# Transformer block: cosine attention, then softmax-gated mixture of expert MLPs

A Trainium2 kernel in raw Bass, and a series of changes to it. Each change is traced through the code, then its result is given.

The attention phase walks over 16 images in a software pipeline: while the 64 score units of one image run, small "jobs" prepare the next image and finish the previous one. PE writes each job's output into one of two banks of `ps_m` and raises `s_job`; the scalar engine takes the kinds in `ON_SCALAR` and raises `s_job_act`, and the vector engine takes the others and raises `s_job_done`. `count`, `jobs_before` and `wait_taken` turn the static job list into semaphore values, also for images given by a loop variable. The MLP phase then reads the tokens back from DRAM in blocks of 512, splits weights and activations into high and low fp16 parts, runs four gated experts and stores the result. All engines are ordered by explicit semaphores.

## The inputs

The reference program's inputs, by name, type and shape:

~~~text
x: float32 [16, 192, 32, 32]
L0_conv_temperature: float32 [8, 1, 1]
L0_conv_qkv_w: float32 [576, 192]
L0_conv_qkv_b: float32 [576]
L0_conv_proj_w: float32 [192, 192]
L0_conv_proj_b: float32 [192]
L0_ffn_gate_w: float32 [192, 4]
L0_ffn_gate_b: float32 [4]
L0_ffn_w1: float32 [4, 192, 768]
L0_ffn_b1: float32 [4, 768]
L0_ffn_w2: float32 [4, 768, 192]
L0_ffn_b2: float32 [4, 192]
~~~

## The kernel

This version passes the check below. Parts that the changes do not touch are left out, as marked.

~~~python
from contextlib import ExitStack
import concourse.bass as bass
from concourse import mybir
F32 = mybir.dt.float32
F16 = mybir.dt.float16
I32 = mybir.dt.int32
ALU = mybir.AluOpType
ACT = mybir.ActivationFunctionType
AX = mybir.AxisListType
B, C, NTOK = 16, 192, 1024
NH, HD = 8, 24
P = 128
HC = C // 2
NT = NTOK // P
HALF = 512
QKV = 3 * C
QCOLS = QKV // 2
NE, HID = 4, 4 * C
NK = HID // P
WSCALE = 64.0
EXP_RANGE = 60.0
KROWS = 4 * HD
GH = NH // 2
UNITS = NH * NT
PRING = 8
QRING = 2
LN1_EPS, LN2_EPS, NORM_EPS = 1e-6, 1e-5, 1e-12
MAGIC = 1597463007.0
PRODUCTS = [(0, 0, P), (1, 1, P), (2, 2, P), (0, 3, P), (1, 4, 64)]
class Steps:
    def __init__(self, eng, sem, base=0):
        self.eng, self.sem, self.base, self.n = eng, sem, base, 0
    def mark(self, ins):
        ins.then_inc(self.sem, 1)
        self.n += 1
        return self.n
    def wait(self, n):
        self.eng.wait_ge(self.sem, self.base + n)
    def now(self, ins):
        self.wait(self.mark(ins))
def rsqrt(eng, steps, v, y, t, part):
    if part == 0:
        rsqrt_guess(eng, steps, v, y, t)
    steps.now(eng.scalar_tensor_tensor(t, y, -0.5, y, ALU.mult, ALU.mult))
    steps.now(eng.tensor_tensor(t, t, v, ALU.mult))
    steps.now(eng.scalar_tensor_tensor(y, t, 1.5, y, ALU.add, ALU.mult))
def rsqrt_guess(eng, steps, v, y, t):
    steps.now(eng.tensor_scalar(t.bitcast(I32), v.bitcast(I32), 1, None, ALU.logical_shift_right))
    steps.now(eng.tensor_scalar(y.bitcast(I32), t.bitcast(I32), -1.0, MAGIC, ALU.mult, ALU.add))
def mean_and_var(eng, steps, stats, mean, var, t, eps, done=None):
    steps.mark(eng.tensor_tensor(mean, stats[:, :, 1], stats[:, :, 4], ALU.add))
    steps.mark(eng.tensor_tensor(t, stats[:, :, 1], stats[:, :, 4], ALU.subtract))
# ... lines 53 to 55 left out
    steps.now(eng.tensor_scalar(var, var, 1.0 / C, eps, ALU.mult, ALU.add))
    steps.now(eng.tensor_tensor(t, t, t, ALU.mult))
    last = eng.tensor_tensor(var, var, t, ALU.add)
    if done is None:
        steps.now(last)
    else:
        last.then_inc(done, 1)
def post_order():
    out = []
    for r in range(NT + 2):
        out += [(k, r - lag) for lag, k in enumerate("abc") if 0 <= r - lag < NT]
    return out
ROUND0, ROUND = 13, 5
POST_SLOTS = [(1, 3, 4), (1, 3, 4)] + [(3, 4)] * (NT - 1)
def unit_jobs():
    post = iter(post_order())
    jobs = {u: [("x", u)] for u in range(NT)}
    jobs.update({u: [next(post)] for u in range(NT, ROUND0 - 1)})
    jobs[ROUND0 - 1] = [("n", 0)]
    for r in range(NT + 2):
        u = ROUND0 + ROUND * r
        jobs.update({u + v: [] for v in range(ROUND)})
        if r < NT:
            jobs[u].append(("u", r))
            jobs[u + 1].append(("v", r))
        if r >= 2:
            jobs[u].append(("q", r - 2))
            jobs[u + 2].append(("k", r - 2))
        if r + 1 < NT:
            jobs[u + 2].append(("n", r + 1))
        for v in POST_SLOTS[r] if r <= NT else ():
            jobs[u + v].append(next(post))
    assert next(post, None) is None and jobs[ROUND0 + ROUND * (NT + 1) + 2][-1] == ("k", NT - 1)
    return jobs
JOBS = unit_jobs()
ON_SCALAR = "qkn"
PRE_STEPS = 63
POST_STEPS = 8
def has_pre(img):
    return not isinstance(img, int) or img + 1 < B
def has_post(img):
    return not isinstance(img, int) or img >= 1
def jobs_at(img, u):
    return [(k, t) for k, t in JOBS.get(u, []) if (has_post(img) if k in "abc" else has_pre(img))]
def jobs_of(img):
    return [j for u in range(UNITS) for j in jobs_at(img, u)]
def count(jobs, scalar=None):
    return sum(scalar is None or (k in ON_SCALAR) == scalar for k, _ in jobs)
def jobs_before(img, scalar=None):
    if isinstance(img, int) and img <= 1 or isinstance(img, int) and img == B:
        return sum(count(jobs_of(i), scalar) for i in range(-1, img))
    return jobs_before(1, scalar) + count(jobs_of(2), scalar) * (img - 1)
def attention_phase(nc, ctx, x, temp, qkv_w, qkv_b, proj_w, proj_b, x1_tokens):
    def sb(name, shape, dt=F32):
        return ctx.enter_context(nc.sbuf_tensor(name, shape, dt))
    def sem(name):
        return ctx.enter_context(nc.semaphore(name))
    x_img = x.rearrange("b (k c) h w -> b c k (h w)", k=2)
    x1_img = x1_tokens.rearrange("(b t p) c -> b p t c", p=P, t=NT)
    ident = sb("ident", [P, P])
    ident16 = sb("ident16", [P, P], F16)
    w_qkv = sb("w_qkv", [P, 5, QKV], F16)
    w_proj = sb("w_proj", [HC, 2, C])
    bias_qkv = sb("bias_qkv", [P, QKV])
    bias_proj = sb("bias_proj", [P, C])
    temps = sb("temps", [P, NH])
    shift = sb("shift", [P, 2, NH])
    x_in = sb("x_in", [HC, 2, NTOK])
    x_tok = sb("x_tok", [P, NT, C])
# ... lines 125 to 151 left out
    ps_s = ctx.enter_context(nc.psum_tensor("ps_s", [P, 2, 2, HALF], F32))
    ps_o = ctx.enter_context(nc.psum_tensor("ps_o", [P, 2, HALF], F32))
    ps_m = ctx.enter_context(nc.psum_tensor("ps_m", [P, 2, HALF], F32))
# ... lines 155 to 162 left out
    with nc.Block() as block:
        @block.sync
        def _(sp):
            wv = qkv_w.rearrange("(j r) c -> r j c", r=HC)
            sp.dma_start(w_src[:, :, 0:C], wv).then_inc(s_wload, 16)
            sp.dma_start(w_src[:, :, C:2 * C], wv).then_inc(s_wload, 16)
            sp.dma_start(p_src, proj_w.rearrange("(j r) c -> r j c", r=HC)).then_inc(s_wload, 16)
            sp.dma_start(bias_qkv[:, :], qkv_b.rearrange("(a n) -> a n", a=1).to_broadcast([P, QKV])).then_inc(s_bload, 16)
            sp.dma_start(bias_proj[:, :], proj_b.rearrange("(a n) -> a n", a=1).to_broadcast([P, C])).then_inc(s_bload, 16)
            sp.dma_start(temps[:, :], temp.rearrange("h a b -> (a b) h").to_broadcast([P, NH])).then_inc(s_bload, 16)
        @block.gpsimd
        def _(pool):
            pool.memset(ident[:, :], 0.0).then_inc(s_zero, 1)
            pool.memset(ident16[:, :], 0.0).then_inc(s_zero, 1)
            pool.wait_ge(s_zero, 2)
            for m in (ident, ident16):
                pool.affine_select(out=m[:, :], in_=m[:, :], compare_op=ALU.not_equal, fill=1.0, base=0,
                                   pattern=[[-1, P]], channel_multiplier=1).then_inc(s_const, 1)
            own = Steps(pool, s_const, 2)
            own.now(pool.memset(v_aug[:, :, :, :, HD:HD + 1], 1.0))
            own.now(pool.memset(v_aug[:, :, :, :, HD + 1:32], 0.0))
            pool.memset(x1[:, 0, 0:1], 0.0).then_inc(s_x1_free, 16)
        @block.tensor
        def _(pe):
            pe.wait_ge(s_const, 1)
            pe.wait_ge(s_wload, 48)
            n = 0
            for s, lo in ((0, 0), (1, P), (2, 64)):
                for j in range(6):
                    if n >= 2:
                        pe.wait_ge(s_wt_free, n - 1)
                    pe.transpose(ps_m[:, n % 2, 0:HC], w_src[:, j, lo:lo + P], ident[0:HC, 0:HC]).then_inc(s_wt, 1)
                    n += 1
            for k in range(2):
                for j in range(2):
                    pe.wait_ge(s_wt_free, n - 1)
                    pe.transpose(ps_m[0:HC, n % 2, 0:HC], p_src[:, j, k * HC:(k + 1) * HC],
                                 ident[0:HC, 0:HC]).then_inc(s_wt, 1)
                    n += 1
        @block.vector
        def _(dve):
            st = Steps(dve, s_setup)
            n = 0
            for s in range(3):
                for j in range(6):
                    dve.wait_ge(s_wt, n + 1)
                    dve.tensor_scalar(w_f32[:, s, j * HC:(j + 1) * HC], ps_m[:, n % 2, 0:HC], WSCALE, None,
                                      ALU.mult).then_inc(s_wt_free, 1)
                    n += 1
            for k in range(2):
                for j in range(2):
                    dve.wait_ge(s_wt, n + 1)
                    dve.tensor_copy(w_proj[:, k, j * HC:(j + 1) * HC],
                                    ps_m[0:HC, n % 2, 0:HC]).then_inc(s_wt_free, 1)
                    n += 1
            dve.wait_ge(s_wt_free, n)
            st.now(dve.tensor_copy(w_qkv[:, 0:3, :], w_f32))
            st.now(dve.tensor_tensor(w_qkv[:, 3, :], w_f32[:, 0, :], w_qkv[:, 0, :], ALU.subtract))
            st.now(dve.tensor_tensor(w_qkv[0:64, 4, :], w_f32[0:64, 1, :], w_qkv[0:64, 1, :], ALU.subtract))
            dve.wait_ge(s_bload, 48)
            st.now(dve.memset(minus_half[:, :], -0.5))
            st.now(dve.tensor_scalar(shift[:, 0, :], temps[:, :], -1.0, None, ALU.mult))
            st.now(dve.tensor_tensor(shift[:, 1, :], shift[:, 0, :], temps[:, :], ALU.max))
            st.now(dve.tensor_scalar(shift[:, 0, :], shift[:, 1, :], -EXP_RANGE, 0.0, ALU.add, ALU.max))
            st.now(dve.tensor_scalar(shift[:, 1, :], shift[:, 0, :], -1.0, None, ALU.mult))
    s_x = sem("s_x")
    s_job = sem("s_job")
    s_job_done = sem("s_job_done")
    s_job_act = sem("s_job_act")
    s_xn = sem("s_xn")
# ... lines 233 to 244 left out
    def wait_taken(eng, img, job):
        n = job if isinstance(job, int) else jobs_of(img).index(job)
        if n < 0:
            img, n = img - 1, n + len(jobs_of(img - 1))
        scalar = jobs_of(img)[n][0] in ON_SCALAR
        eng.wait_ge(s_job_act if scalar else s_job_done,
                    jobs_before(img, scalar) + count(jobs_of(img)[:n + 1], scalar))
    def sp_image(sp, img):
        if not isinstance(img, int) or img + 2 < B:
            sp.wait_ge(s_job, jobs_before(img) + jobs_of(img).index(("x", NT - 1)) + 1)
            nxt = img + 2 if isinstance(img, int) else (img + 2) % B
            sp.dma_start(x_in[:, :, :], x_img[nxt]).then_inc(s_x, 16)
        if has_post(img):
            wait_taken(sp, img, ("c", NT - 1))
            sp.dma_start(x1_img[img - 1], x1[:, :, :]).then_inc(s_x1_free, 16)
    def scores(pe, img, par, u):
        g, m, j = u // (UNITS // 2), u % (UNITS // 2) // GH, u % GH
        h = g * GH + j
        if u == 0:
            wait_taken(pe, img, -1)
        if not (isinstance(img, int) and UNITS * img + u < 2):
            pe.wait_ge(s_probs, UNITS * img + (u - 1))
        for f in range(2):
            mm = pe.matmul(ps_s[:, u % 2, f, :], stacks[:, par, 1, h, m * P:(m + 1) * P],
                           stacks[:, par, 0, h, f * HALF:(f + 1) * HALF], start=True, stop=True)
        mm.then_inc(s_scores, 1)
    def pv(pe, img, par, k):
        p, f = k // 2, k % 2
        g, m = p // (UNITS // 4), p % (UNITS // 4) // 2
        if f == 0:
            pe.wait_ge(s_probs, UNITS * img + 2 * p + 2)
        if p % (UNITS // 4) == 0 and not (isinstance(img, int) and img == 0 and g == 0):
            pe.wait_ge(s_o, 4 * img + 2 * g + f - 1)
        for u in (2 * p, 2 * p + 1):
            j = u % GH
            mm = pe.matmul(ps_o[32 * j:32 * j + 32, f, :], v_aug[:, par, m, g * GH + j, :],
                           probs[:, u % PRING, f * HALF:(f + 1) * HALF], start=(m == 0), stop=(m == NT - 1))
        mm.then_inc(s_pv, 1)
    def products(pe, out, slot, cols):
        for i, (c, w, rows) in enumerate(PRODUCTS):
            mm = pe.matmul(out, xn_t[0:rows, slot, c, :], w_qkv[0:rows, w, cols], start=(i == 0), stop=(i == 4))
        return mm
    def pe_job(pe, img, par, n, job):
        kind, t = job
        bank = ps_m[:, n % 2, :]
        if not (isinstance(img, int) and img == -1 and n < 2):
            wait_taken(pe, img, n - 2)
        tile = slice(t * P, (t + 1) * P)
        npre = NT * (img + 1)
        if kind == "x":
            if t == 0:
                pe.wait_ge(s_x, 16 * (img + 2))
            for k in range(2):
                mm = pe.transpose(bank[:, k * HC:(k + 1) * HC], x_in[:, k, tile], ident[0:HC, 0:HC])
        elif kind == "n":
            pe.wait_ge(s_xn, npre + t + 1)
# ... lines 301 to 321 left out
        elif kind == "b":
            wait_taken(pe, img, ("a", t))
            for k in range(2):
                mm = pe.transpose(bank[0:HC, k * P:(k + 1) * P], o_norm[:, t % 2, k * HC:(k + 1) * HC], ident[:, :])
        else:
            wait_taken(pe, img, ("b", t))
            for k in range(2):
                mm = pe.matmul(bank[:, 0:C], o_t[:, t % 2, k, :], w_proj[:, k, :], start=(k == 0), stop=(k == 1))
        mm.then_inc(s_job, 1)
    def pe_image(pe, img, par, attend=True):
        n = 0
        for u in range(UNITS):
            if attend:
                scores(pe, img, par, u)
            if u >= 3 and attend:
                pv(pe, img, par, u - 3)
            elif u < 3 and has_post(img):
                pv(pe, img - 1, 1 - par, UNITS - 3 + u)
            for job in jobs_at(img, u):
                pe_job(pe, img, par, n, job)
                n += 1
    def act_image(act, img, par, attend=True):
        n = 0
        for u in range(UNITS):
            if attend:
                act.wait_ge(s_scores, UNITS * img + u + 1)
                if not (isinstance(img, int) and UNITS * img + u < PRING):
                    act.wait_ge(s_pv, UNITS * img + 2 * ((u - PRING) // 2) + 2)
                h = u // (UNITS // 2) * GH + u % GH
                act.activation(probs[:, u % PRING, :], ps_s[:, u % 2, :, :].rearrange("p f n -> p (f n)"),
                               ACT.Exp, bias=shift[:, 1, h:h + 1], scale=temps[:, h:h + 1]).then_inc(s_probs, 1)
            for kind, t in jobs_at(img, u):
                if kind in ON_SCALAR:
                    act.wait_ge(s_job, jobs_before(img) + n + 1)
                if kind == "n":
                    act.activation(xn_t[:, t % 2, :, :].rearrange("p k n -> p (k n)"),
                                   ps_m[:, n % 2, :].bitcast(F16)[:, 0:3 * P], ACT.Copy).then_inc(s_job_act, 1)
                elif kind in "qk":
                    act.activation(stacks[:, 1 - par, "qk".index(kind), :, t * P:(t + 1) * P],
                                   ps_m[:, n % 2, :].bitcast(F16)[0:KROWS, :].rearrange("p (h n) -> p h n", h=NH),
                                   ACT.Copy).then_inc(s_job_act, 1)
                n += 1
    def take_o(dve, img, par, g, f):
        dve.wait_ge(s_pv, UNITS * img + UNITS // 2 * (g + 1) - 1 + f)
        dve.tensor_copy(o_sb[:, par, g, f * HALF:(f + 1) * HALF], ps_o[:, f, :]).then_inc(s_o, 1)
    def dve_job(dve, img, par, n, job, pre, post):
        kind, t = job
        done = jobs_before(img, False) + count(jobs_of(img)[:n], False)
        bank = ps_m[:, n % 2, :]
        dve.wait_ge(s_job, jobs_before(img) + n + 1)
        if not (isinstance(img, int) and img == -1 and n == 0):
            dve.wait_ge(s_job_done, done)
        nxt = 1 - par
        if kind == "x":
            if t == 0 and not (isinstance(img, int) and img == -1):
                dve.wait_ge(s_res, img + 1)
            dve.bn_stats(stats[:, t, :], bank[:, 0:C])
            dve.tensor_copy(x_tok[:, t, :], bank[:, 0:C]).then_inc(s_job_done, 1)
        elif kind == "u":
            dve.scalar_tensor_tensor(qk[:, t, :, :].rearrange("p h d -> p (h d)")[:, 0:QCOLS], bank[:, 0:QCOLS],
                                     1.0 / WSCALE, bias_qkv[:, 0:QCOLS], ALU.mult, ALU.add).then_inc(s_job_done, 1)
        elif kind == "v":
            dve.scalar_tensor_tensor(v_aug[:, nxt, t, :, 0:HD], bank[:, HC:HC + C].rearrange("p (h d) -> p h d", d=HD),
                                     1.0 / WSCALE, bias_qkv[:, 2 * C:QKV].rearrange("p (h d) -> p h d", d=HD),
                                     ALU.mult, ALU.add)
            dve.scalar_tensor_tensor(qk[:, t, :, :].rearrange("p h d -> p (h d)")[:, QCOLS:2 * C], bank[:, 0:HC],
                                     1.0 / WSCALE, bias_qkv[:, QCOLS:2 * C], ALU.mult, ALU.add).then_inc(s_job_done, 1)
        elif kind == "a":
            o = bank[:, 0:2 * P].rearrange("p (h d) -> p h d", d=32)
            post.now(dve.reciprocal(o_rec[:, :], o[:, :, HD]))
            dve.tensor_tensor(o_norm[:, t % 2, :].rearrange("p (h d) -> p h d", d=HD), o[:, :, 0:HD],
                              o_rec[:, :].unsqueeze(2).to_broadcast([P, NH, HD]), ALU.mult).then_inc(s_job_done, 1)
        elif kind == "b":
            dve.tensor_copy(o_t[:, t % 2, :, :].rearrange("p k n -> p (k n)"),
                            bank[0:HC, 0:2 * P]).then_inc(s_job_done, 1)
        else:
            if t == 0:
                dve.wait_ge(s_x1_free, 16 * img)
                if not has_pre(img):
                    dve.wait_ge(s_res, img)
            dve.tensor_tensor(x1[:, t, :], bank[:, 0:C], x_res[:, nxt, t, :], ALU.add).then_inc(s_job_done, 1)
    def split_rows(dve, img, t, pre):
        if t == 0:
            dve.wait_ge(s_rstd, img + 2)
        else:
            dve.wait_ge(s_xn, NT * (img + 1) + t)
        if t >= 2:
            wait_taken(dve, img, ("n", t - 2))
        pre.now(dve.tensor_scalar(xn[:, :], x_tok[:, t, :], mean[:, t:t + 1], rstd[:, t:t + 1],
                                  ALU.subtract, ALU.mult))
        pre.now(dve.tensor_copy(xn_split[:, t % 2, 0:C], xn[:, :]))
        dve.tensor_tensor(xn_split[:, t % 2, C:2 * C], xn[:, :], xn_split[:, t % 2, 0:C],
                          ALU.subtract).then_inc(s_xn, 1)
    def head_norms(dve, img, t, pre):
        wait_taken(dve, img, ("v", t))
        if not (isinstance(img, int) and img == -1 and t == 0):
            dve.wait_ge(s_sumsq, NT * (img + 1) + t)
        pre.now(dve.tensor_tensor(qk_sq[:, :, :], qk[:, t, :, :], qk[:, t, :, :], ALU.mult))
        dve.tensor_reduce(sumsq[:, t, :], qk_sq[:, :, :], AX.X, ALU.add).then_inc(s_sumsq, 1)
    def split_heads(dve, img, t, pre, part):
        q2, k2 = (qk[:, t, NH * i:NH * (i + 1), :].unsqueeze(2).to_broadcast([P, NH, 2, HD]) for i in range(2))
        qs, ks = (qk_split[:, t % QRING, NH * i:NH * (i + 1), :, :] for i in range(2))
        if part == 0:
            dve.wait_ge(s_inv, NT * (img + 1) + t + 1)
# ... lines 426 to 434 left out
        else:
            dve.tensor_tensor(ks[:, :, 2:4, :], k2, ks[:, :, 0:2, :], ALU.subtract).then_inc(s_qk, 1)
    def pool_image(pool, img, par):
        pool.wait_ge(s_var, img + 2)
        pool.tensor_tensor(rstd[:, :], var[:, :], minus_half[:, 0:NT], ALU.pow).then_inc(s_rstd, 1)
        for t in range(NT):
            pool.wait_ge(s_sumsq, NT * (img + 1) + t + 1)
            pool.tensor_tensor(inv_norm[:, t, :], sumsq[:, t, :], minus_half[:, :], ALU.pow).then_inc(s_inv, 1)
        if has_post(img):
            wait_taken(pool, img, ("c", NT - 1))
        else:
            wait_taken(pool, img, ("x", NT - 1))
        pool.tensor_tensor(x_res[:, 1 - par, :, :], x_tok[:, :, :],
                           bias_proj[:, :].unsqueeze(1).to_broadcast([P, NT, C]), ALU.add).then_inc(s_res, 1)
# ... lines 449 to 484 left out
        def _(sp):
            sp.dma_start(x_in[:, :, :], x_img[0]).then_inc(s_x, 16)
            sp_image(sp, -1)
            sp_image(sp, 0)
            with sp.Fori(0, B // 2 - 1) as i:
                for k in range(2):
                    sp_image(sp, i * 2 + 1 + k)
            sp_image(sp, B - 1)
            sp_image(sp, B)
            sp.wait_ge(s_x1_free, 16 * (B + 1))
        @block.tensor
        def _(pe):
            pe_image(pe, -1, 1, attend=False)
            pe_image(pe, 0, 0)
            with pe.Fori(0, B // 2 - 1) as i:
                for k in range(2):
                    pe_image(pe, i * 2 + 1 + k, 1 - k)
            pe_image(pe, B - 1, 1)
            pe_image(pe, B, 0, attend=False)
        @block.scalar
        def _(act):
            act_image(act, -1, 1, attend=False)
            act_image(act, 0, 0)
            with act.Fori(0, B // 2 - 1) as i:
                for k in range(2):
                    act_image(act, i * 2 + 1 + k, 1 - k)
            act_image(act, B - 1, 1)
        @block.gpsimd
        def _(pool):
            pool_image(pool, -1, 1)
            pool_image(pool, 0, 0)
            with pool.Fori(0, B // 2 - 1) as i:
                for k in range(2):
                    pool_image(pool, i * 2 + 1 + k, 1 - k)
        @block.vector
        def _(dve):
            dve_image(dve, -1, 1, attend=False)
            dve_image(dve, 0, 0)
            with dve.Fori(0, B // 2 - 1) as i:
                for k in range(2):
                    dve_image(dve, i * 2 + 1 + k, 1 - k)
            dve_image(dve, B - 1, 1)
            dve_image(dve, B, 0, attend=False)
BT = 4
BTOK = BT * P
NBLK = B * NTOK // BTOK
STEPS = NE * NK
LAG = 2
HBUF, HSPLIT = 3, 4
MLP_PRE_STEPS = 59
SPLIT_STEPS = 3
F_AT, N_AT, G_AT = 4, 11, 15
EXP_AT, GATE_AT = 16, 17
def mlp_jobs_at(blk, n):
    post = not isinstance(blk, int) or blk >= 1
    pre = not isinstance(blk, int) or blk + 1 < NBLK
    jobs = []
    if post and F_AT <= n < F_AT + BT:
        jobs.append(("f", n - F_AT))
    if pre and N_AT <= n < N_AT + BT:
        jobs.append(("n", n - N_AT))
    if pre and n == G_AT:
        jobs.append(("g", 0))
    return jobs
def mlp_job_base(blk):
    if isinstance(blk, int) and blk <= 0:
        return (BT + 1) * (blk + 1)
    if isinstance(blk, int) and blk == NBLK:
        return mlp_job_base(blk - 1) + BT
    return 2 * (BT + 1) + (2 * BT + 1) * (blk - 1)
def mlp_phase(nc, ctx, x1_tokens, gate_w, gate_b, w1, b1, w2, b2, out):
    def sb(name, shape, dt=F32):
        return ctx.enter_context(nc.sbuf_tensor(name, shape, dt))
    def sem(name):
        return ctx.enter_context(nc.semaphore(name))
# ... lines 560 to 597 left out
    ps_h = ctx.enter_context(nc.psum_tensor("ps_h", [P, HBUF, BTOK], F32))
    ps_y = ctx.enter_context(nc.psum_tensor("ps_y", [P, 2, 2, 512], F32))
    ps_j = ctx.enter_context(nc.psum_tensor("ps_j", [P, 512], F32))
# ... lines 601 to 606 left out
    s_out = sem("m_out")
    def weight_parts(e):
        a, b = stage1[:, e % 2, :, :], stage2[:, e % 2, :, :]
        return [(a[:, 0, :], w1_sb[:, e, 0, :], w1_sb[:, e, 3, :]),
                (a[0:64, 1, :], w1_sb[0:64, e, 1, :], w1_sb[0:64, e, 4, :]),
                (b, w2_sb[:, e, 0, :, :], w2_sb[:, e, 1, :, :])]
    gate_parts = [(stage_g[:, 0, :], wg_sb[:, 0, :], wg_sb[:, 3, :]),
                  (stage_g[0:64, 1, :], wg_sb[0:64, 1, :], wg_sb[0:64, 4, :])]
    with nc.Block() as block:
        @block.sync
        def _(sp):
            for e in range(NE):
                if e >= 2:
                    sp.wait_ge(s_setup, SPLIT_STEPS * (e - 1))
                for s, (lo, hi, at) in enumerate(((0, P, 0), (P, C, 0), (64, C, 0))):
                    sp.dma_start(stage1[at:at + hi - lo, e % 2, s, :], w1[e, lo:hi, :]).then_inc(s_wl[e % 2], 16)
                sp.dma_start(stage1[64:P, e % 2, 1, :], w1[e, 0:64, :]).then_inc(s_wl[e % 2], 16)
                sp.dma_start(stage2[:, e % 2, :, :], w2[e].rearrange("(k p) c -> p k c", p=P)).then_inc(s_wl[e % 2], 16)
        @block.scalar
        def _(act):
            for s, (lo, hi) in enumerate(((0, P), (P, C), (64, C))):
                act.dma_start(stage_g[0:hi - lo, s, :], gate_w[lo:hi, :]).then_inc(s_bl, 16)
            act.dma_start(stage_g[64:P, 1, :], gate_w[0:64, :]).then_inc(s_bl, 16)
            act.dma_start(stage_b[:, :], b1.rearrange("e (k p) -> (e k) p", p=P)).then_inc(s_bl, 16)
            act.dma_start(bias2[:, :, :], b2.rearrange("(a e) c -> a e c", a=1).to_broadcast([P, NE, C])).then_inc(s_bl, 16)
            act.dma_start(bias_g[:, :], gate_b.rearrange("(a e) -> a e", a=1).to_broadcast([P, NE])).then_inc(s_bl, 16)
            for e in range(NE):
                act.wait_ge(s_wl[e % 2], 80 * (e // 2 + 1))
                act.activation(w1_sb[:, e, 0:3, :], stage1[:, e % 2, :, :], ACT.Copy, scale=WSCALE)
                act.activation(w2_sb[:, e, 0, :, :], stage2[:, e % 2, :, :], ACT.Copy, scale=WSCALE).then_inc(s_hi, 1)
            act.wait_ge(s_bl, 16 * 7)
            act.activation(wg_sb[:, 0:3, :], stage_g[:, :, :], ACT.Copy, scale=WSCALE).then_inc(s_hi, 1)
        @block.gpsimd
        def _(pool):
            pool.memset(ident[:, :], 0.0).then_inc(s_zero, 1)
            pool.memset(ident16[:, :], 0.0).then_inc(s_zero, 1)
            pool.memset(lower[:, :, :], 0.0).then_inc(s_zero, 1)
            pool.wait_ge(s_zero, 3)
            for m in (ident, ident16):
                pool.affine_select(out=m[:, :], in_=m[:, :], compare_op=ALU.not_equal, fill=1.0, base=0,
                                   pattern=[[-1, P]], channel_multiplier=1).then_inc(s_const, 1)
            own = Steps(pool, s_const, 2)
            for i in range(1, NE):
                own.now(pool.memset(lower[:, i, 0:i], 1.0))
            pool.memset(y_out[:, 0, 0:1], 0.0).then_inc(s_out, 16)
        @block.tensor
        def _(pe):
            pe.wait_ge(s_const, 1)
            pe.wait_ge(s_bl, 16 * 7)
            pe.transpose(ps_j[:, 0:NE * NK], stage_b[:, :], ident[0:NE * NK, 0:NE * NK]).then_inc(s_b1, 1)
        @block.vector
        def _(dve):
            st = Steps(dve, s_setup)
            for e in range(NE):
                dve.wait_ge(s_hi, e + 1)
                for a, hi, lo in weight_parts(e):
                    st.mark(dve.scalar_tensor_tensor(lo, a, WSCALE, hi, ALU.mult, ALU.subtract))
            dve.wait_ge(s_hi, NE + 1)
            for a, hi, lo in gate_parts:
                st.mark(dve.scalar_tensor_tensor(lo, a, WSCALE, hi, ALU.mult, ALU.subtract))
            dve.wait_ge(s_b1, 1)
            dve.tensor_copy(bias1[:, :], ps_j[:, 0:NE * NK])
    s_x1 = sem("m_x1")
    s_job = sem("m_job")
    s_job_done = sem("m_job_done")
    s_xn = sem("m_xn")
    s_w1 = sem("m_h")
    s_gelu = sem("m_gelu")
    s_h = sem("m_hsplit")
    s_w2 = sem("m_y")
    s_acc = sem("m_acc")
    s_logit = sem("m_logit")
    s_exp = sem("m_exp")
    s_acc0 = sem("m_acc0")
    s_pre = sem("m_pre")
    s_own = sem("m_own")
    def first(blk):
        return isinstance(blk, int) and blk == -1
    def sp_block(sp, blk, img, half):
        if not isinstance(blk, int) or blk >= 1:
            sp.wait_ge(s_job_done, mlp_job_base(blk) + BT)
            sp.dma_start(out_img[img][:, :, half * BTOK:(half + 1) * BTOK], y_out[:, :, :]).then_inc(s_out, 16)
        if not isinstance(blk, int) or blk + 2 < NBLK:
            nxt = blk + 2 if isinstance(blk, int) else (blk + 2) % NBLK
            sp.wait_ge(s_acc0, blk + 2)
            sp.dma_start(x1_in[:, :, :], x1_blk[nxt]).then_inc(s_x1, 16)
    def first_product(pe, blk, par, n):
        e, k = n // NK, n % NK
        if n == 0:
            pe.wait_ge(s_job_done, mlp_job_base(blk))
        if not (isinstance(blk, int) and STEPS * blk + n < HBUF):
            pe.wait_ge(s_gelu, STEPS * blk + n - HBUF + 1)
        for i, (c, w, rows) in enumerate(PRODUCTS):
            mm = pe.matmul(ps_h[:, n % HBUF, :], w1_sb[0:rows, e, w, k * P:(k + 1) * P], xn_t[0:rows, par, c, :],
                           start=(i == 0), stop=(i == 4))
        mm.then_inc(s_w1, 1)
# ... lines 703 to 715 left out
    def pe_mlp_job(pe, blk, par, base, j, job):
        kind, t = job
        if not (first(blk) and j == 0):
            pe.wait_ge(s_job_done, base + j)
        if kind == "f":
            if t == 0:
# ... lines 722 to 736 left out
    def pe_block(pe, blk, par, main=True):
        base, j = mlp_job_base(blk), 0
        for n in range(STEPS):
            if main:
                first_product(pe, blk, par, n)
            if n >= LAG and main:
                second_product(pe, blk, n - LAG)
            elif n < LAG and (not isinstance(blk, int) or blk >= 1):
                second_product(pe, blk - 1, STEPS - LAG + n)
            for job in mlp_jobs_at(blk, n):
                pe_mlp_job(pe, blk, par, base, j, job)
                j += 1
    def act_block(act, blk, main=True):
        for n in range(STEPS):
            if main:
                act.wait_ge(s_w1, STEPS * blk + n + 1)
                if not (isinstance(blk, int) and STEPS * blk + n < HSPLIT):
                    act.wait_ge(s_w2, STEPS * blk + n - HSPLIT + 1)
                act.activation(h_split[:, n % HSPLIT, 0, :], ps_h[:, n % HBUF, :], ACT.Gelu, bias=bias1[:, n:n + 1],
                               scale=1.0 / WSCALE)
                if not (isinstance(blk, int) and STEPS * blk + n < HBUF):
                    act.wait_ge(s_h, STEPS * blk + n - HBUF + 1)
                act.activation(h_f32[:, n % HBUF, :], ps_h[:, n % HBUF, :], ACT.Gelu, bias=bias1[:, n:n + 1],
                               scale=1.0 / WSCALE).then_inc(s_gelu, 1)
            if n == EXP_AT and (not isinstance(blk, int) or blk + 1 < NBLK):
                act.wait_ge(s_logit, blk + 2)
                act.activation(expo[:, :, :], logits[:, :, :], ACT.Exp).then_inc(s_exp, 1)
    def pool_block(pool, blk):
        for n in range(STEPS):
            pool.wait_ge(s_gelu, STEPS * blk + n + 1)
            if not (isinstance(blk, int) and STEPS * blk + n < HSPLIT):
                pool.wait_ge(s_w2, STEPS * blk + n - HSPLIT + 1)
            pool.tensor_tensor(h_split[:, n % HSPLIT, 1, :], h_f32[:, n % HBUF, :], h_split[:, n % HSPLIT, 0, :],
                               ALU.subtract).then_inc(s_h, 1)
    def add_expert(dve, blk, par, e, own):
        dve.wait_ge(s_w2, STEPS * blk + (e + 1) * NK)
        for t in range(BT):
            ins = dve.scalar_tensor_tensor(acc[:, par, t, :], ps_y[:, e % 2, t // 2, (t % 2) * C:(t % 2 + 1) * C],
                                           gates_w[:, par, t, e:e + 1], acc[:, par, t, :], ALU.mult, ALU.add)
            if t < BT - 1:
                own.mark(ins)
        ins.then_inc(s_acc, 1)
        dve.wait_ge(s_acc, NE * blk + e + 1)
    def mlp_dve_job(dve, blk, par, base, j, job, pre):
        kind, t = job
        dve.wait_ge(s_job, base + j + 1)
        if not (first(blk) and j == 0):
            dve.wait_ge(s_job_done, base + j)
        if kind == "f":
            if t == 0:
                dve.wait_ge(s_out, 16 * blk)
            dve.tensor_copy(y_out[:, :, t * P:(t + 1) * P],
                            ps_j[0:HC, 0:2 * P].rearrange("p (k n) -> p k n", k=2)).then_inc(s_job_done, 1)
        elif kind == "n":
            dve.tensor_copy(xn_t[:, 1 - par, :, t * P:(t + 1) * P],
                            ps_j[:, :].bitcast(F16)[:, 0:3 * P].rearrange("p (k n) -> p k n", k=3)).then_inc(s_job_done, 1)
        else:
            dve.scalar_tensor_tensor(logits[:, :, :], ps_j[:, 0:BT * NE].rearrange("p (t e) -> p t e", e=NE),
                                     1.0 / WSCALE, bias_g[:, :].unsqueeze(1).to_broadcast([P, BT, NE]),
                                     ALU.mult, ALU.add).then_inc(s_job_done, 1)
            dve.wait_ge(s_job_done, base + j + 1)
            pre.now(dve.tensor_reduce(top[:, :], logits[:, :, :], AX.X, ALU.max))
            dve.tensor_tensor(logits[:, :, :], logits[:, :, :], top[:, :].unsqueeze(2).to_broadcast([P, BT, NE]),
                              ALU.subtract).then_inc(s_logit, 1)
    def gate_weights(dve, blk, nxt, pre):
        dve.wait_ge(s_exp, blk + 2)
        dve.wait_ge(s_logit, blk + 2)
# ... lines 804 to 821 left out
        pre.now(dve.tensor_scalar(gates_w[:, nxt, :, :], gates[:, nxt, :, :], 1.0 / WSCALE, None, ALU.mult))
    def start_acc(dve, blk, nxt, t, pre):
        src = x1_in[:, t, :]
        for e in range(NE):
            ins = dve.scalar_tensor_tensor(acc[:, nxt, t, :], bias2[:, e, :], gates[:, nxt, t, e:e + 1], src,
                                           ALU.mult, ALU.add)
            src = acc[:, nxt, t, :]
            if t < BT - 1 or e < NE - 1:
                pre.now(ins)
        if t == BT - 1:
            ins.then_inc(s_acc0, 1)
            dve.wait_ge(s_acc0, blk + 2)
    def dve_block(dve, blk, par, main=True):
        base, j = mlp_job_base(blk), 0
        has_pre = not isinstance(blk, int) or blk + 1 < NBLK
        has_post = not isinstance(blk, int) or blk >= 1
        nxt = 1 - par
        pre = Steps(dve, s_pre, MLP_PRE_STEPS * (blk + 1))
        own = Steps(dve, s_own, NE * (BT - 1) * blk)
        if has_post:
            own.base = own.base - (BT - 1)
        for n in range(STEPS):
            if n == 2 and has_post:
                add_expert(dve, blk - 1, nxt, NE - 1, own)
            if main and n in (8, 14, 20):
                add_expert(dve, blk, par, (n - 8) // NK, own)
            if has_pre:
                if n == 3:
                    dve.wait_ge(s_x1, 16 * (blk + 2))
                    for t in range(BT):
                        pre.mark(dve.bn_stats(stats[:, t, :], x1_in[:, t, :]))
                    pre.wait(pre.n)
                if n == 4:
                    mean_and_var(dve, pre, stats, mean[:, :], var[:, :], tmp4[:, :], LN2_EPS)
                if n in (5, 6, 7):
                    rsqrt(dve, pre, var[:, :], rstd[:, :], tmp4[:, :], n - 5)
                if n == 8:
                    if not first(blk):
                        dve.wait_ge(s_xn, blk + 1)
                    for t in range(BT):
                        pre.mark(dve.tensor_scalar(xn[:, t, :], x1_in[:, t, :], mean[:, t:t + 1],
                                                   rstd[:, t:t + 1], ALU.subtract, ALU.mult))
                    pre.wait(pre.n)
                if n == 9:
                    pre.now(dve.tensor_copy(xn_split[:, :, 0:C], xn[:, :, :]))
                if n == 10:
                    dve.tensor_tensor(xn_split[:, :, C:2 * C], xn[:, :, :], xn_split[:, :, 0:C],
                                      ALU.subtract).then_inc(s_xn, 1)
            for job in mlp_jobs_at(blk, n):
                mlp_dve_job(dve, blk, par, base, j, job, pre)
                j += 1
            if has_pre:
                if n == GATE_AT:
                    gate_weights(dve, blk, nxt, pre)
                if n in (18, 19, 21, 22):
                    start_acc(dve, blk, nxt, (18, 19, 21, 22).index(n), pre)
        if has_pre:
            assert pre.n == MLP_PRE_STEPS, pre.n
    with nc.Block() as block:
        @block.sync
        def _(sp):
            sp.dma_start(x1_in[:, :, :], x1_blk[0]).then_inc(s_x1, 16)
            sp_block(sp, -1, 0, 0)
            sp_block(sp, 0, 0, 0)
            with sp.Fori(0, NBLK // 2 - 1) as i:
                for k in range(2):
                    sp_block(sp, i * 2 + 1 + k, i, k)
            sp_block(sp, NBLK - 1, B - 1, 0)
            sp_block(sp, NBLK, B - 1, 1)
            sp.wait_ge(s_out, 16 * (NBLK + 1))
        @block.tensor
        def _(pe):
            pe_block(pe, -1, 1, main=False)
            pe_block(pe, 0, 0)
            with pe.Fori(0, NBLK // 2 - 1) as i:
                for k in range(2):
                    pe_block(pe, i * 2 + 1 + k, 1 - k)
            pe_block(pe, NBLK - 1, 1)
            pe_block(pe, NBLK, 0, main=False)
        @block.scalar
        def _(act):
            act_block(act, -1, main=False)
            act_block(act, 0)
            with act.Fori(0, NBLK // 2 - 1) as i:
                for k in range(2):
                    act_block(act, i * 2 + 1 + k)
            act_block(act, NBLK - 1)
        @block.gpsimd
        def _(pool):
            pool_block(pool, 0)
            with pool.Fori(0, NBLK // 2 - 1) as i:
                for k in range(2):
                    pool_block(pool, i * 2 + 1 + k)
            pool_block(pool, NBLK - 1)
        @block.vector
        def _(dve):
            dve_block(dve, -1, 1, main=False)
            dve_block(dve, 0, 0)
            with dve.Fori(0, NBLK // 2 - 1) as i:
                for k in range(2):
                    dve_block(dve, i * 2 + 1 + k, 1 - k)
            dve_block(dve, NBLK - 1, 1)
            dve_block(dve, NBLK, 0, main=False)
_INS = ['x', 'L0_conv_temperature', 'L0_conv_qkv_w', 'L0_conv_qkv_b', 'L0_conv_proj_w', 'L0_conv_proj_b',
        'L0_ffn_gate_w', 'L0_ffn_gate_b', 'L0_ffn_w1', 'L0_ffn_b1', 'L0_ffn_w2', 'L0_ffn_b2']
_OUTS = [((B, C, 32, 32), 'float32')]
def metaformer_block(nc, x, temp, qkv_w, qkv_b, proj_w, proj_b, gate_w, gate_b, w1, b1, w2, b2, out, x1_tokens=None):
    if x1_tokens is None:
        x1_tokens = nc.dram_tensor("x1_tokens", [B * NTOK, C], F32, kind="Internal").ap()
    with ExitStack() as ctx:
        attention_phase(nc, ctx, x, temp, qkv_w, qkv_b, proj_w, proj_b, x1_tokens)
    with ExitStack() as ctx:
        mlp_phase(nc, ctx, x1_tokens, gate_w, gate_b, w1, b1, w2, b2, out)
def kernel(**inputs):
    import numpy as _np
    import concourse.bacc as _bacc
    from concourse.bass_utils import run_bass_kernel_spmd as _run
    nc = _bacc.Bacc("TRN2", target_bir_lowering=False, num_devices=1)
    arrays, args = {}, []
    for name in _INS:
        a = _np.ascontiguousarray(inputs[name])
        arrays[f"in_{name}_dram"] = a
        args.append(nc.dram_tensor(f"in_{name}_dram", a.shape, mybir.dt.from_np(a.dtype), kind="ExternalInput").ap())
    for i, (shape, dtype) in enumerate(_OUTS):
        dt = mybir.dt.from_np(_np.dtype(dtype))
        args.append(nc.dram_tensor(f"out_{i}_dram", shape, dt, kind="ExternalOutput").ap())
# ... lines 948 to 951 left out
~~~

## The check

Each version is built for the chip and then run in the instruction-level simulator with its race detector on. The run must end, and the outputs must be finite and agree with the reference within bounds. A version can fail by a data race (a PSUM bank conflict among them), a semaphore race, a deadlock, NaN or inf, wrong values, a read of memory that it has not written, or a refusal by the build. The simulator fills memory that was never written with NaN and refuses most reads of bytes that still belong to an earlier tile.

## Change 1, to the kernel above

~~~diff
--- before.py
+++ after.py
@@ -261,7 +261,9 @@
         g, m, j = u // (UNITS // 2), u % (UNITS // 2) // GH, u % GH
         h = g * GH + j
         if u == 0:
-            wait_taken(pe, img, -1)
+            last = jobs_of(img - 1)
+            for kind in "qk":
+                wait_taken(pe, img, last.index((kind, NT - 1)) - len(last))
         if not (isinstance(img, int) and UNITS * img + u < 2):
             pe.wait_ge(s_probs, UNITS * img + (u - 1))
         for f in range(2):
@@ -356,7 +358,7 @@
                 if kind == "n":
                     act.activation(xn_t[:, t % 2, :, :].rearrange("p k n -> p (k n)"),
                                    ps_m[:, n % 2, :].bitcast(F16)[:, 0:3 * P], ACT.Copy).then_inc(s_job_act, 1)
-                elif kind in "qk":
+                elif kind in ON_SCALAR:
                     act.activation(stacks[:, 1 - par, "qk".index(kind), :, t * P:(t + 1) * P],
                                    ps_m[:, n % 2, :].bitcast(F16)[0:KROWS, :].rearrange("p (h n) -> p h n", h=NH),
                                    ACT.Copy).then_inc(s_job_act, 1)
~~~

The change makes `scores` wait at `u == 0` for the previous image's last "q" and last "k" jobs by name, and lets `act_image` choose its `stacks` branch by `ON_SCALAR`. Two things are to be checked: whether the negative indices give `wait_taken` the right counts for integer and loop-variable images, and whether only "q" and "k" jobs reach `"qk".index(kind)`.

The last post job sits at unit 57, so `jobs_of(img - 1)` ends with `("q", 7)` from unit 58 and `("k", 7)` from unit 60. The list has 48 entries for image 0 and 72 for a loop variable; in both, the indices come out as -2 and -1, and `wait_taken` adds the same length back. At image 0 it asks `s_job_act` for 23 and 24. In the loop's first trip the image is 1, and `jobs_before` gives 48 - 24 = 24 for the image before it, so the waits are 47 and 48. Images -1 and 0 raise exactly 48, because an image with pre jobs has 24 scalar jobs with or without post jobs. The count at "k" 7 needs every earlier "q" and "k" copy complete.

In `act_image` the branch `if kind == "n"` stands ahead of `elif kind in ON_SCALAR`. With "qkn" that leaves "q" and "k", which `"qk".index(kind)` maps to 0 and 1. The kinds "x", "u", "v", "a", "b" and "c" match neither branch. Each scalar job waits on `s_job` and raises `s_job_act` once.

Verdict: it passes the check.

Result: the version passed the check.

## Change 2, to the kernel above

~~~diff
--- before.py
+++ after.py
@@ -88,7 +88,7 @@
     assert next(post, None) is None and jobs[ROUND0 + ROUND * (NT + 1) + 2][-1] == ("k", NT - 1)
     return jobs
 JOBS = unit_jobs()
-ON_SCALAR = "qkn"
+ON_SCALAR = "kn"
 PRE_STEPS = 63
 POST_STEPS = 8
 def has_pre(img):
@@ -386,6 +386,9 @@
                                      ALU.mult, ALU.add)
             dve.scalar_tensor_tensor(qk[:, t, :, :].rearrange("p h d -> p (h d)")[:, QCOLS:2 * C], bank[:, 0:HC],
                                      1.0 / WSCALE, bias_qkv[:, QCOLS:2 * C], ALU.mult, ALU.add).then_inc(s_job_done, 1)
+        elif kind == "q":
+            dve.tensor_copy(stacks[:, nxt, 0, :, t * P:(t + 1) * P],
+                            bank.bitcast(F16)[0:KROWS, :].rearrange("p (h n) -> p h n", h=NH)).then_inc(s_job_done, 1)
         elif kind == "a":
             o = bank[:, 0:2 * P].rearrange("p (h d) -> p h d", d=32)
             post.now(dve.reciprocal(o_rec[:, :], o[:, :, HD]))
~~~

The change removes "q" from `ON_SCALAR` and gives `dve_job` a branch that copies "q" tiles into `stacks`, leaving the `kind in "qk"` branch of `act_image` as it stands. Two things are to be checked: whether each "q" job is copied by one engine and raises only the semaphore that counts it, and whether `scores` at `u == 0` waits for the last "q" write to `stacks`.

In `act_image` the wait on `s_job` stands under `if kind in ON_SCALAR`, and "q" is not in "kn". The copy below it is still chosen by `kind in "qk"`. The scalar engine therefore copies every "q" tile too, with no wait, and raises `s_job_act`, while `count` puts "q" on `s_job_done`.

Image -1 meets this first. `("q", 0)` is job 16, in bank 0 of `ps_m`; the scalar job ahead of it is `("n", 2)`, job 14, in the same bank. PE may start job 16 only when job 14 is taken, and has job 15 to run before it. The scalar engine goes straight from 14 to 16 and reads 96 rows of all 1024 fp16 columns, the whole bank. Job 14 supplies `3 * P` = 384 of these, and the "u" and "v" jobs are read over 288 of 512 fp32 columns. The rest of the bank is not yet written.

`scores` holds a second fault: at image 0 it waits for `s_job_act` at 16 and for no `s_job_done` count of `("q", 7)`. It follows image -1's jobs, so the unwritten bank is met first.

Verdict: it reads memory that it has not written, or goes out of bounds.

Result: the version read memory that it had not written, or went out of bounds.

~~~text
RuntimeError: Attempt to read data for psum tensor ps_m (id: 3) accessed memory that's partially uninitialized
~~~

## Change 3, on top of change 1

This one passes the check and is taken as given; later changes start from it.

~~~diff
--- before.py
+++ after.py
@@ -88,7 +88,7 @@
     assert next(post, None) is None and jobs[ROUND0 + ROUND * (NT + 1) + 2][-1] == ("k", NT - 1)
     return jobs
 JOBS = unit_jobs()
-ON_SCALAR = "qkn"
+ON_SCALAR = "kn"
 PRE_STEPS = 63
 POST_STEPS = 8
 def has_pre(img):
@@ -388,6 +388,9 @@
                                      ALU.mult, ALU.add)
             dve.scalar_tensor_tensor(qk[:, t, :, :].rearrange("p h d -> p (h d)")[:, QCOLS:2 * C], bank[:, 0:HC],
                                      1.0 / WSCALE, bias_qkv[:, QCOLS:2 * C], ALU.mult, ALU.add).then_inc(s_job_done, 1)
+        elif kind == "q":
+            dve.tensor_copy(stacks[:, nxt, 0, :, t * P:(t + 1) * P],
+                            bank.bitcast(F16)[0:KROWS, :].rearrange("p (h n) -> p h n", h=NH)).then_inc(s_job_done, 1)
         elif kind == "a":
             o = bank[:, 0:2 * P].rearrange("p (h d) -> p h d", d=32)
             post.now(dve.reciprocal(o_rec[:, :], o[:, :, HD]))
~~~

## Change 4, on top of change 3

~~~diff
--- before.py
+++ after.py
@@ -88,7 +88,7 @@
     assert next(post, None) is None and jobs[ROUND0 + ROUND * (NT + 1) + 2][-1] == ("k", NT - 1)
     return jobs
 JOBS = unit_jobs()
-ON_SCALAR = "kn"
+ON_SCALAR = "qkn"
 PRE_STEPS = 63
 POST_STEPS = 8
 def has_pre(img):
~~~

The change puts "q" back into `ON_SCALAR`, leaving the "q" branch of `dve_job` and the two named waits of `scores` in the code. Two things are to be checked: whether each "q" job is copied into `stacks` by the scalar engine alone and counted on `s_job_act`, and whether the two waits of `scores` at `u == 0` cover the last "q" and "k" writes.

In `act_image` "q" now satisfies `if kind in ON_SCALAR`, so the scalar engine waits on `s_job`, copies the tile into `stacks` at `"qk".index("q")` = 0 and raises `s_job_act` once. `dve_job` keeps a "q" branch, yet the diff leaves its caller alone. In the kernel above, with the same "qkn", `dve_job` has no such branch: a "q" job handed to it would fall into the final `else`, write `x1` and raise `s_job_done` beyond what `count` gives. That kernel is correct, so under "qkn" no "q" job reaches `dve_job`, and the branch issues nothing.

Both named waits of `scores` now select `s_job_act`. `jobs_of(img - 1)` ends with `("q", 7)` and `("k", 7)`, indices -2 and -1. At image 0 the waits are for 23 and 24: eight "n", eight "q", then seven or eight "k". For a loop variable equal to 1 the base is 48 - 24 = 24, and the waits are 47 and 48, the second being the total after two images of 24 scalar jobs. At 24 or 48 every "q" and "k" copy of the earlier image is complete.

Verdict: it passes the check.

Result: the version passed the check.
